# A change to a kernel

A Trainium2 kernel in Tile for eight cores. Each change is traced through the code before it is run; then its result is given, and at the end why.

## The reference

~~~python
import numpy as np
import jax
import jax.numpy as jnp
def _softmax(x, axis=-1):
    return jax.nn.softmax(x, axis=axis)
def _gelu(x):
    return jax.nn.gelu(x, approximate=True)
def _silu(x):
    return jax.nn.silu(x)
def _sigmoid(x):
    return jax.nn.sigmoid(x)
def _layernorm(x, axis=-1, eps=1e-05):
    m = jnp.mean(x, axis=axis, keepdims=True)
    v = jnp.var(x, axis=axis, keepdims=True)
    return (x - m) / jnp.sqrt(v + eps)
def _scatter_add(tgt, idx, src, axis=0):
    return tgt.at[idx].add(src)
def _segment_sum(src, seg, n):
    return jax.ops.segment_sum(src, seg, n)
kernel_name = 'mk_macaron_d1_jaxref_r8_c54fbb'
def setup_float32(seed: int=0):
    np.random.seed(seed)
    _w = jnp.asarray
    def _L0_attn_setup():
        import jax, jax.numpy as jnp
        import numpy as np
        key = jax.random.key(0)
        ks = jax.random.split(key, 5)
        B, T, D = (4, 512, 128)
        x = jax.random.normal(ks[0], (B, T, D), dtype=jnp.float32)
        Wqkv = jax.random.normal(ks[1], (D, 3 * D), dtype=jnp.float32) * D ** (-0.5)
        bqkv = jax.random.normal(ks[2], (3 * D,), dtype=jnp.float32) * 0.02
        Wout = jax.random.normal(ks[3], (D, D), dtype=jnp.float32) * D ** (-0.5)
        bout = jax.random.normal(ks[4], (D,), dtype=jnp.float32) * 0.02
        return {'x': x, 'Wqkv': Wqkv, 'bqkv': bqkv, 'Wout': Wout, 'bout': bout}
    _L0_attn_in = _L0_attn_setup()
    def _L0_ffn_setup():
        import jax, jax.numpy as jnp
        import numpy as np
        N_EMBD = 128
        NUM_EXPERTS = 8
        TOP_K = 2
        D_FF = 4 * N_EMBD
        B, S = (4, 256)
        key = jax.random.key(0)
        ks = jax.random.split(key, 7)
        scale = lambda fan_in: 1.0 / np.sqrt(fan_in)
        x = jax.random.normal(ks[0], (B, S, N_EMBD), dtype=jnp.float32)
        W_router = jax.random.normal(ks[1], (N_EMBD, NUM_EXPERTS), dtype=jnp.float32) * scale(N_EMBD)
        b_router = jnp.zeros((NUM_EXPERTS,), dtype=jnp.float32)
        W1 = jax.random.normal(ks[2], (NUM_EXPERTS, N_EMBD, D_FF), dtype=jnp.float32) * scale(N_EMBD)
        b1 = jnp.zeros((NUM_EXPERTS, D_FF), dtype=jnp.float32)
        W2 = jax.random.normal(ks[3], (NUM_EXPERTS, D_FF, N_EMBD), dtype=jnp.float32) * scale(D_FF)
        b2 = jnpp = jnp.zeros((NUM_EXPERTS, N_EMBD), dtype=jnp.float32)
        return {'x': x, 'W_router': W_router, 'b_router': b_router, 'W1': W1, 'b1': b1, 'W2': W2, 'b2': b2}
    _L0_ffn_in = _L0_ffn_setup()
    _d = {'L0_attn_x': _L0_attn_in['x'], 'L0_attn_Wqkv': _L0_attn_in['Wqkv'], 'L0_attn_bqkv': _L0_attn_in['bqkv'], 'L0_attn_Wout': _L0_attn_in['Wout'], 'L0_attn_bout': _L0_attn_in['bout'], 'L0_ffn_W_router': _L0_ffn_in['W_router'], 'L0_ffn_b_router': _L0_ffn_in['b_router'], 'L0_ffn_W1': _L0_ffn_in['W1'], 'L0_ffn_b1': _L0_ffn_in['b1'], 'L0_ffn_W2': _L0_ffn_in['W2'], 'L0_ffn_b2': _L0_ffn_in['b2']}
    _x0 = _d['L0_attn_x']
    _d['L0_attn_x'] = jax.random.normal(jax.random.fold_in(jax.random.key(0), 1), (4, 512, 128), dtype=_x0.dtype)
    del _x0
    return _d
def reference_float32(L0_attn_x, L0_attn_Wqkv, L0_attn_bqkv, L0_attn_Wout, L0_attn_bout, L0_ffn_W_router, L0_ffn_b_router, L0_ffn_W1, L0_ffn_b1, L0_ffn_W2, L0_ffn_b2):
    def _L0_attn_ref(x, Wqkv, bqkv, Wout, bout):
        import jax, jax.numpy as jnp
        import numpy as np
        qkv = jnp.einsum('btd,de->bte', x, Wqkv) + bqkv
        q, k, v = jnp.split(qkv, 3, axis=-1)
        q = q / jnp.linalg.norm(q, axis=-1, keepdims=True)
        k = k / jnp.linalg.norm(k, axis=-1, keepdims=True)
        kv = jnp.sum(k * v, axis=-2, keepdims=True)
        out = q * kv
        return jnp.einsum('btd,de->bte', out, Wout) + bout
    def _L0_ffn_ref(x, W_router, b_router, W1, b1, W2, b2):
        import jax, jax.numpy as jnp
        import numpy as np
        N_EMBD = 128
        NUM_EXPERTS = 8
        TOP_K = 2
        D_FF = 4 * N_EMBD
        B, S = (4, 256)
        Bv, Sv, D = x.shape
        flat_x = x.reshape(-1, D)
        T = flat_x.shape[0]
        logits = flat_x @ W_router + b_router
        top_vals, top_idx = jax.lax.top_k(logits, TOP_K)
        neg_inf = jnp.full_like(logits, -jnp.inf)
        sparse_logits = neg_inf.at[jnp.arange(T)[:, None], top_idx].set(top_vals)
        router_weights = jax.nn.softmax(sparse_logits, axis=-1)
        final_output = jnp.zeros_like(flat_x)
        for e in range(NUM_EXPERTS):
            expert_mask = jnp.any(top_idx == e, axis=-1)
            h = jax.nn.relu(flat_x @ W1[e] + b1[e])
            y = h @ W2[e] + b2[e]
            w = router_weights[:, e] * expert_mask.astype(x.dtype)
            final_output = final_output + y * w[:, None]
        return final_output.reshape(Bv, Sv, D)
    x = L0_attn_x
    x = x + 0.5 * _L0_ffn_ref(_layernorm(x, axis=-1), L0_ffn_W_router, L0_ffn_b_router, L0_ffn_W1, L0_ffn_b1, L0_ffn_W2, L0_ffn_b2)
    x = x + _L0_attn_ref(_layernorm(x, axis=-1), L0_attn_Wqkv, L0_attn_bqkv, L0_attn_Wout, L0_attn_bout)
    x = x + 0.5 * _L0_ffn_ref(_layernorm(x, axis=-1), L0_ffn_W_router, L0_ffn_b_router, L0_ffn_W1, L0_ffn_b1, L0_ffn_W2, L0_ffn_b2)
    return x
_drawn_inputs = setup_float32
def setup_float32(seed=0):
    import zlib
    import numpy as np
    out = dict(_drawn_inputs(seed))
    spreads = {'L0_ffn_b_router': (0.0, 0.1), 'L0_ffn_b1': (0.0, 0.1), 'L0_ffn_b2': (0.0, 0.1)}
    factors = {'L0_attn_bqkv': 2.812}
    for name, (base, spread) in spreads.items():
        noise = np.random.default_rng([zlib.crc32(name.encode()), seed]).standard_normal(out[name].shape)
        drawn = base * np.exp(spread * noise) if base else spread * noise
        out[name] = jnp.asarray(drawn.astype(out[name].dtype))
    for name, factor in factors.items():
        out[name] = (out[name] * factor).astype(out[name].dtype)
    return out
def setup_inputs():
    return {k: jnp.asarray(v).astype(jnp.bfloat16) for k, v in setup_float32(0).items()}
def reference(**inputs):
    out = reference_float32(**{k: v.astype(jnp.float32) for k, v in inputs.items()})
    return jax.tree.map(lambda v: v.astype(jnp.bfloat16), out)
~~~

## The kernel

This version passes the check below.

~~~python
from concourse import mybir, bass
from concourse.libnrt import PhysicalAddress, get_dma_mask_from_physical, logical_to_physical_core_id
from concourse.masks import make_identity
BF = mybir.dt.bfloat16
F32 = mybir.dt.float32
ET = mybir.EngineType
POOL = ET.Pool
SP = ET.SP
A = mybir.ActivationFunctionType
ALU = mybir.AluOpType
AX = mybir.AxisListType
ALL = [list(range(8))]
E, D, FF, C = 8, 128, 512, 4
RESERVE = {"H": 3, "Y": 2, "S": 1, "T": 1, "U": 1, "O": 1, "B": 1, "F": 1}
BIAS = (4000, 0)
PEN = (0, 0)
OFF = {}
DELTA = {}
FORCE = {}
SEED, NOISE, LOOK = 1, 0, 250
ORDER = (
    "5D 15P 16P 0D 6D 17D 53P 7A 9D 55P 14A 8A 54D 12A 10P 13G 57P 56A 11D 1P 59P 29D 58A 3D 2D 39P 40P 30D 4D 31A 60D 61P 41A 36A 18P 38A 74P 32A 37G 33D "
    "62A 63P 19D 42P 65P 75D 64A 71P 34P 67P 66A 20D 35D 86P 21D 72D 76P 22A 77P 87A 136P 23D 43D 73P 24D 78A 44D 80P 25D 26G 45D 68A 83P 97D 79P 98D 84A "
    "88P 137D 89P 81A 27P 85P 99D 154P 46A 102D 82P 90A 101D 139P 47D 28D 155A 92P 48D 100D 104P 50G 151P 93D 140A 91P 49D 138P 94A 103D 51P 148P 152A 105D "
    "69P 52D 95P 106D 149A 96P 162D 169P 142P 107D 70A 141P 170D 131G 143A 108P 111D 150P 112D 163D 109A 145P 115G 113A 110P 166D 114A 144P 146A 116D 156P "
    "164D 118A 147P 117D 157P 168D 120A 153P 119D 121A 165D 158A 122P 159A 123D 160P 167D 124G 161P 125D 171D 126A 129P 132D 130A 195G 172P 133D 127A 175D "
    "128A 134P 173A 176D 135D 177A 179G 174P 200D 178A 210P 201D 180D 202A 204D 211A 189D 203A 182A 212P 181D 205P 209A 193P 207A 206D 190A 213D 208G 194D "
    "223P 184A 214D 183D 191A 244P 215D 185A 192A 224D 216A 186P 241P 245A 229P 187D 242A 217D 225P 188G 218D 238P 219D 230A 220G 243P 196D 249D 247P 246A "
    "226P 197D 239A 221P 255D 198P 235P 222D 227A 199D 231P 240P 260D 236A 270P 261D 254D 256P 262A 248P 264D 232P 271A 251D 263A 269A 272P 267A 265P 233A "
    "237P 268G 273D 266D 228P 274D 295P 275D 253D 301P 276A 234P 296A 277D 257D 292P 302A 278D 297P 279D 280G 250D 286P 293A 313D 303P 252D 287A 281P 294P "
    "315D 283P 282D 312D 288P 284A 289P 310D 316P 298P 290A 285P 317D 304P 258D 299A 291P 309D 259G 305A 300P 311D 306A 307P 314D 308P 318D 319G "
)
BB2 = 0
STEP, ZT = 390, 3
NACC = (2, 1, 1, 1)
LN2 = 0.6931471805599453
def input_shard_spec():
    return {"L0_attn_x": ("core_a", ("core_b", "hbm"), None)}
def peer(arm, r):
    lg = arm.logical
    ph = logical_to_physical_core_id(lg - lg % 8 + r, arm.node_id_4, trn_type="TRN2")
    pa = PhysicalAddress.from_phys(ph)
    return pa.pnc, pa.rid, get_dma_mask_from_physical(arm.pa.phys, ph)
def quarters(m):
    bits = [i for i in range(16) if m >> i & 1]
    k = len(bits) // 4
    return [sum(1 << i for i in bits[j * k:(j + 1) * k]) for j in range(4)]
LAT = {
    "P": {"P": 0, "A": 197, "D": 197, "G": 300},
    "A": {"P": 187, "A": 150, "D": 152, "G": 160},
    "D": {"P": 181, "A": 128, "D": 127, "G": 155},
    "G": {"P": 190, "A": 150, "D": 160, "G": 96},
}
WARM_AT, THROTTLE_AT = 4990, 8400
def pe_time(cols, t):
    if t < WARM_AT:
        return cols * 0.833
    if t < THROTTLE_AT:
        return cols * 0.4167 + 2.5 * max(1, cols // 128)
    return cols * 0.516
class Plan:
    def __init__(self, pools):
        self.ops = []
        self.pools = pools
        self.users = {}
        self.base = 0
        self.tag = ''
        self.accs = {}
        self.acc = {}
    def op(self, engs, fn, deps=(), rel=0, alloc=None, use=(), extra=0, bias=0, chain=None, tail=0):
        i = len(self.ops)
        deps = [d for d in deps if d is not None]
        self.ops.append(dict(tag=self.tag, engs=engs, fn=fn, deps=deps, rel=rel, alloc=alloc, use=list(use), extra=extra, chain=chain, tail=tail, bias=bias + self.base + OFF.get(self.tag, 0)))
        for k in use:
            self.users.setdefault(k, []).append(i)
        return i
    def replay(self):
        ops = self.ops
        free = {e: 0.0 for e in "PADG"}
        done, eng, slot, start, kend = {}, {}, {}, {}, {}
        slots = {p: [(0.0, None)] * k for p, k in self.pools.items()}
        left = {k: len(v) for k, v in self.users.items()}
        accs = {c: [None] * k for c, k in self.accs.items()}
        order = []
        for w in ORDER.split():
            i, e = int(w[:-1]), w[-1]
            o = ops[i]
            t = max([o["rel"], free[e]] + [done[d] + LAT[eng[d]][e] + ops[d]["extra"] + (79 if e == "D" and o["use"] and eng[d] == "D" else 0) for d in o["deps"]])
            if o["chain"]:
                v = accs[o["chain"]]
                j = min(range(len(v)), key=lambda j: -1 if v[j] is None else done[v[j]])
                self.acc[i] = (j, v[j] is None)
                t = max(t, 0 if v[j] is None else done[v[j]] + 206)
                v[j] = i
            if o["alloc"]:
                p, k = o["alloc"]
                st, si = min((s[0], j) for j, s in enumerate(slots[p]) if s[1] is None)
                t = max(t, st)
                slots[p][si] = (0.0, k)
                slot[k] = (p, si)
            d = o["engs"][e]
            d = d[0] if isinstance(d, tuple) else d
            start[i], eng[i] = t, e
            done[i] = free[e] = t + (pe_time(d, t) if e == "P" else d)
            for k in o["use"]:
                left[k] -= 1
                kend[k] = max(kend.get(k, 0), done[i])
                if left[k] == 0:
                    p, j = slot[k]
                    slots[p][j] = (kend[k] + 187, None)
            order.append(i)
        assert len(order) == len(ops)
        order.sort(key=lambda i: (start[i], done[i]))
        return order, start, done, eng, slot
    def run(self):
        ops = self.ops
        n = len(ops)
        succ = [[] for _ in range(n)]
        for i, o in enumerate(ops):
            for d in o["deps"]:
                succ[d].append(i)
        def dur(i, e, t):
            v = ops[i]["engs"][e]
            v = v[0] if isinstance(v, tuple) else v
            return pe_time(v, t) if e == "P" else v
        def pen(i, e):
            v = ops[i]["engs"][e]
            return v[1] if isinstance(v, tuple) else 0
        bl = [0.0] * n
        for i in reversed(range(n)):
            o = ops[i]
            best = min(dur(i, e, 1e9) for e in o["engs"])
            tail = 0
            for s in succ[i]:
                lat = min(LAT[e][f] for e in o["engs"] for f in ops[s]["engs"])
                tail = max(tail, lat + bl[s])
            bl[i] = best + o["extra"] + tail + o["tail"]
        bl = [b + o["bias"] for b, o in zip(bl, ops)]
        z = SEED
        for i in range(n):
            bl[i] += DELTA.get(i, 0)
            z = (z * 1103515245 + 12345) & 0x7fffffff
            bl[i] += NOISE * (z / 0x7fffffff - 0.5)
        free = {e: 0.0 for e in "PADG"}
        done, eng, slot, start = {}, {}, {}, {}
        slots = {p: [(0.0, None)] * k for p, k in self.pools.items()}
        left = {k: len(v) for k, v in self.users.items()}
        accs = {c: [None] * k for c, k in self.accs.items()}
        kend = {}
        need = [len(o["deps"]) for o in ops]
        ready = [i for i in range(n) if not need[i]]
        rtime = {}
        order = []
        while ready:
            cand = []
            for i in ready:
                o = ops[i]
                si, st = None, 0.0
                if o["alloc"]:
                    p = o["alloc"][0]
                    fr = [(s[0], j) for j, s in enumerate(slots[p]) if s[1] is None]
                    if len(fr) < RESERVE[o["alloc"][1][0]]:
                        continue
                    st, si = min(fr)
                engs = (FORCE[i],) if i in FORCE and FORCE[i] in o["engs"] else o["engs"]
                for e in engs:
                    r = rtime.get((i, e))
                    if r is None:
                        r = max([o["rel"]] + [done[d] + LAT[eng[d]][e] + ops[d]["extra"] + (79 if e == "D" and o["use"] and eng[d] == "D" else 0) for d in o["deps"]])
                        rtime[i, e] = r
                    t = max(r, st, free[e])
                    if o["chain"]:
                        t = max(t, min(-1 if d is None else done[d] + 206 for d in accs[o["chain"]]))
                    cand.append((t, t + dur(i, e, t), i, e, si))
            assert cand, "no operation can run"
            best = {}
            for c in cand:
                if c[2] not in best or c[1] + pen(c[2], c[3]) < best[c[2]][1] + pen(c[2], best[c[2]][3]):
                    best[c[2]] = c
            picks = []
            for e in "PADG":
                ce = [c for c in best.values() if c[3] == e]
                if not ce:
                    continue
                m = min(c[0] for c in ce)
                top = max((c for c in ce if c[0] <= m + LOOK), key=lambda c: (bl[c[2]], -c[2]))
                fill = [c for c in ce if c[1] <= top[0] + 30 and c[2] != top[2]]
                if top[0] > m and fill:
                    top = max(fill, key=lambda c: (bl[c[2]], -c[2]))
                picks.append(top)
            t, f, i, e, si = min(picks, key=lambda c: (c[0], -bl[c[2]]))
            o = ops[i]
            ready.remove(i)
            for j in succ[i]:
                need[j] -= 1
                if not need[j]:
                    ready.append(j)
            start[i], done[i], eng[i], free[e] = t, f, e, f
            if o["chain"]:
                v = accs[o["chain"]]
                j = min(range(len(v)), key=lambda j: -1 if v[j] is None else done[v[j]])
                self.acc[i] = (j, v[j] is None)
                v[j] = i
            if o["alloc"]:
                p, k = o["alloc"]
                slots[p][si] = (0.0, k)
                slot[k] = (p, si)
            for k in o["use"]:
                left[k] -= 1
                kend[k] = max(kend.get(k, 0), f)
                if left[k] == 0:
                    p, j = slot[k]
                    slots[p][j] = (kend[k] + 187, None)
            order.append(i)
        assert len(order) == n
        order.sort(key=lambda i: (start[i], done[i]))
        return order, start, done, eng, slot
def kernel(tc, ins, outs):
    nc = tc.nc
    x = ins["L0_attn_x"]
    out = outs[0]
    with (
        tc.sbuf_pool(name="cst", bufs=1) as cst,
        tc.psum_pool(name="ps", bufs=1) as psp,
    ):
        cnt = [0]
        def sb(shape, dt, name):
            cnt[0] += 1
            return cst.tile(shape, dt, name=f"{name}_{cnt[0]}")
        xa = sb([128, 2, D], BF, "xa")
        xb = [xa[:, t, :] for t in range(2)]
        w1 = sb([128, E, FF], BF, "w1")
        w1p = sb([128, E, FF], BF, "w1p")
        w2 = sb([128, E, C * D], BF, "w2")
        wr = sb([128, E], BF, "wr")
        wrh = sb([128, E], BF, "wrh")
        wrl = sb([128, E], BF, "wrl")
        wrf = sb([128, E], F32, "wrf")
        brb = sb([128, E], BF, "brb")
        b2r = sb([E, D], BF, "b2r")
        boutb = sb([128, D], BF, "boutb")
        wqkv = sb([128, 3 * D], BF, "wqkv")
        wqc = sb([128, 3 * D], BF, "wqc")
        bqb = sb([128, 3 * D], BF, "bqb")
        wout = sb([128, D], BF, "wout")
        nc.scalar.preload_act_table_set("natural_log_exp_and_others")
        nc.sync.dma_start(out=xa[:, 0, :], in_=x[0].rearrange("(p i) d -> i p d", i=4))
        for lo, hi in ((0, 1), (1, 2), (2, 3), (3, 4), (4, 5), (5, 6), (6, 7), (7, 8)):
            nc.sync.dma_start(out=w1[:, lo:hi, :], in_=ins["L0_ffn_W1"][lo:hi].rearrange("e d f -> d e f"))
            if lo == 3:
                nc.sync.dma_start(out=xa[:, 1, :], in_=x[1].rearrange("(p i) d -> i p d", i=4))
        for lo, hi in ((0, 1), (1, 2), (2, 4), (4, 6), (6, 7), (7, 8)):
            nc.sync.dma_start(out=w2[:, lo:hi, :], in_=ins["L0_ffn_W2"][lo:hi].rearrange("e (p c) d -> p e (c d)", c=C))
        nc.sync.dma_start(out=wqkv[:], in_=ins["L0_attn_Wqkv"][:, :])
        nc.sync.dma_start(out=bqb[:], in_=ins["L0_attn_bqkv"][:].unsqueeze(0).to_broadcast([128, 3 * D]))
        nc.sync.dma_start(out=wout[:], in_=ins["L0_attn_Wout"][:, :])
        nc.sync.dma_start(out=boutb[:], in_=ins["L0_attn_bout"][:].unsqueeze(0).to_broadcast([128, D]))
        ident = sb([128, 128], BF, "ident")
        idf = sb([128, 128], F32, "idf")
        msub = sb([128, 128], BF, "msub")
        cen = sb([128, 128], BF, "cen")
        warm = sb([128, 512], BF, "warm")
        eps = sb([128, 2], F32, "eps")
        kva = [sb([128, 4], F32, "kva") for t in range(2)]
        gat = [sb([128, 2, 4, D], BF, "gat") for t in range(2)]
        yo = [sb([128, D], BF, "yo") for t in range(2)]
        plan = Plan({"G": 7})
        op = plan.op
        where = {}
        tiles = {}
        scratch = psp.tile([128, 512], F32, name="scratch", offset=7 * 2048)
        def ps(k):
            if k not in tiles:
                bf = k[0] == "T"
                tiles[k] = psp.tile([128, 1024 if bf else 512], BF if bf else F32, name=f"ps{k}", offset=2048 * where[k][1])
            return tiles[k][:, 0:128] if k[0] in "TYOBF" else tiles[k][:]
        def evac(e, dst, src):
            if e == "A":
                nc.scalar.copy(dst, src)
            else:
                nc.vector.tensor_copy(dst, src)
        def mm(o, l, r, start=True, stop=True):
            nc.tensor.matmul(o, l, r, start=start, stop=stop)
        T_W1 = [2805, 3217, 3614, 4034, 4875, 5297, 5694, 6114]
        T_X = [2250, 4311]
        T_B1, T_BR = 4900, 5750
        T_W2 = [6522, 6919, 7713, 7713, 8507, 8507, 8904, 9301]
        T_QKV, T_WR, T_SM = 9614, 4200, 6200
        folded = [None] * E
        keyc = [0]
        def key(p):
            keyc[0] += 1
            return f"{p}{keyc[0]}"
        def fold(e):
            k = key("H")
            m = op({"P": 512}, lambda _: mm(ps(k), msub[:], w1[:, e, :]), rel=T_W1[e], alloc=("G", k))
            folded[e] = op({"A": 478, "D": 598}, lambda g: evac(g, w1p[0:127, e, :], ps(k)[0:127, :]), [m], use=[k])
        def fold_router():
            k = key("S")
            ce = op({"D": 102}, lambda _: nc.vector.tensor_scalar(cen[:], ident[:], -1.0 / 128, None, op0=ALU.add), rel=2600)
            m = op({"P": 8}, lambda _: mm(ps(k)[:, 0:E], cen[:], wr[:]), [ce], rel=T_WR, alloc=("G", k))
            a = op({"D": 73}, lambda _: nc.vector.tensor_copy(wrf[:], ps(k)[:, 0:E]), [m], use=[k])
            b = op({"D": 73}, lambda _: nc.vector.tensor_copy(wrh[:], ps(k)[:, 0:E]), [m], use=[k])
            c = op({"D": 77}, lambda _: nc.vector.tensor_tensor(wrl[:], ps(k)[:, 0:E], wrh[:], op=ALU.subtract), [b], use=[k])
            return a, c, ce
        def fold_qkv():
            k = key("H")
            m = op({"P": 384}, lambda _: mm(ps(k)[:, 0:384], cen[:], wqkv[:]), [wr_ready[2]], rel=T_QKV, alloc=("G", k))
            return op({"A": 371, "D": 465}, lambda g: evac(g, wqc[:], ps(k)[:, 0:384]), [m], use=[k])
        def transposed(src, dep, name, engs={"A": 158, "D": 131}, f32=False, odt=BF):
            k = key("F" if f32 else "T")
            dst = sb([128, D], odt, name)
            m = op({"P": 512 if f32 else 128}, lambda _: nc.tensor.transpose(ps(k), src, (idf if f32 else ident)[:]), dep, alloc=("G", k))
            return dst, op(engs, lambda g: evac(g, dst[:], ps(k)), [m], use=[k])
        def head(xin, dep, rel=0, f32=False):
            s = {}
            st = sb([128, 6], F32, "st")
            mv = sb([128, 2], F32, "mv")
            sc = sb([128, 4], F32, "sc")
            fb = sb([128, D], BF, "fb")
            a = op({"D": 202}, lambda _: nc.vector.bn_stats(st[:], xin), dep, rel=rel)
            b = op({"D": 75}, lambda _: nc.vector.bn_aggr(mv[:], st[:]), [a])
            c = op({"A": 188}, lambda _: nc.scalar.activation(sc[:, 0:1], mv[:, 1:2], A.Ln, bias=eps[:, 0:1]), [b])
            d = op({"A": 94}, lambda _: nc.scalar.activation(fb[:, 127:128], sc[:, 0:1], A.Exp, scale=0.5), [c])
            f = op({"D": 190}, lambda _: nc.vector.tensor_scalar(fb[:, 0:127], xin[:, 0:127], mv[:, 0:1], None, op0=ALU.subtract), [b])
            s["fT"], s["fTi"] = transposed(fb[:], [d, f], "fT")
            h = op({"A": 94}, lambda _: nc.scalar.activation(sc[:, 2:3], sc[:, 0:1], A.Exp, scale=-0.5), [c])
            h2 = op({"G": 175}, lambda _: nc.gpsimd.tensor_scalar(sc[:, 3:4], sc[:, 2:3], 0.5, None, op0=ALU.mult), [h])
            g = op({"A": 94}, lambda _: nc.scalar.activation(sc[:, 1:2], sc[:, 0:1], A.Exp, scale=0.5), [c])
            if f32:
                rT, rTi = transposed(xin, dep, "rT", {"A": 158, "D": 198}, True, F32)
            else:
                r0 = op({"P": 1}, lambda _: None, dep, rel=rel)
                rT, rTi = transposed(xin, [r0], "rT")
            k = key("S")
            def logits(_):
                q = ps(k)[:, 0:E]
                if f32:
                    mm(q, rT[:], wrf[:])
                else:
                    mm(q, rT[:], wrh[:], True, False)
                    mm(q, rT[:], wrl[:], False, True)
            lg = op({"P": 120}, logits, [rTi, *wr_ready[:2]], alloc=("G", k))
            lt = sb([128, E], F32, "lt")
            top = sb([128, 8], F32, "top")
            nv = sb([128, 1], F32, "nv")
            ex = sb([128, E], F32, "ex")
            mk = sb([128, E], F32, "mk")
            sm = sb([128, 1], F32, "sm")
            w = sb([128, E], F32, "w")
            wb = sb([128, E], BF, "wb")
            q0 = op({"D": 138}, lambda _: nc.vector.scalar_tensor_tensor(lt[:], brb[:], sc[:, 1:2], ps(k)[:, 0:E], op0=ALU.mult, op1=ALU.add), [lg, g], rel=T_BR, use=[k])
            q1 = op({"D": 73}, lambda _: nc.vector.max(out=top[:], in_=lt[:]), [q0])
            q2 = op({"D": 130}, lambda _: nc.vector.tensor_scalar(nv[:], top[:, 0:1], sc[:, 2:3], -1.0, op0=ALU.mult, op1=ALU.mult), [q1, h])
            q3 = op({"A": 287}, lambda _: nc.scalar.activation(ex[:], lt[:], A.Exp, bias=nv[:], scale=sc[:, 2:3]), [q2])
            q4 = op({"D": 138}, lambda _: nc.vector.scalar_tensor_tensor(mk[:], lt[:], top[:, 1:2], ex[:], op0=ALU.is_ge, op1=ALU.mult, accum_out=sm[:]), [q3])
            q4 = op({"D": 75}, lambda _: nc.vector.reciprocal(sm[:], sm[:]), [q4])
            q5 = op({"D": 194}, lambda _: nc.vector.tensor_scalar(w[:], mk[:], sm[:], sc[:, 3:4], op0=ALU.mult, op1=ALU.mult), [q4, h2])
            q6 = op({"G": 280}, lambda _: nc.gpsimd.tensor_scalar(wb[:], mk[:], sm[:], 0.5, op0=ALU.mult, op1=ALU.mult), [q4], bias=BB2)
            k2 = key("T")
            wt = sb([E, D], BF, "wt")
            q7 = op({"P": 128}, lambda _: nc.tensor.transpose(ps(k2)[0:E, :], wb[:], ident[:]), [q6], alloc=("G", k2), bias=BB2)
            q8 = op({"A": 158, "D": 131}, lambda g: evac(g, wt[:], ps(k2)[0:E, :]), [q7], use=[k2], bias=BB2)
            s.update(w=w, wi=q5, wt=wt, wti=q8)
            return s
        def moe(s, xin, xdep, yo_, dpen, name, nacc):
            fT, fTi = s["fT"], s["fTi"]
            acc = sb([128, D], F32, "acc")
            accs = [acc] + [sb([128, D], F32, "odd") for _ in range(nacc - 1)]
            plan.accs[name] = nacc
            ops_c = []
            for e in range(E):
                kh, ky = key("H"), key("Y")
                h = sb([128, C, 128], BF, "h")
                wv = w1p[:, e, :].rearrange("d (p c) -> d c p", c=C)
                def up(_, kh=kh, wv=wv):
                    for c in range(C):
                        mm(ps(kh)[:, c * 128:(c + 1) * 128], wv[:, c, :], fT[:])
                def relu(g, kh=kh, h=h):
                    hv = h[:].rearrange("p c t -> p (c t)")
                    if g == "A":
                        nc.scalar.activation(hv, ps(kh), A.Relu)
                    else:
                        nc.vector.tensor_scalar(hv, ps(kh), 0.0, None, op0=ALU.max)
                def down(_, ky=ky, h=h, e=e):
                    for c in range(C):
                        mm(ps(ky), h[:, c, :], w2[:, e, c * D:(c + 1) * D], c == 0, c == C - 1)
                a = op({"P": 512}, up, [fTi, folded[e]], rel=T_B1, alloc=("G", kh))
                if e < E - 1:
                    b = op({"A": 478, "D": (598, dpen)}, relu, [a], use=[kh])
                    c_ = op({"P": 512}, down, [b], rel=T_W2[e], alloc=("G", ky))
                else:
                    def half(g, i, kh=kh, h=h):
                        hv = h[:, 2 * i:2 * i + 2, :].rearrange("p c t -> p (c t)")
                        if g == "A":
                            nc.scalar.activation(hv, ps(kh)[:, 256 * i:256 * i + 256], A.Relu)
                        else:
                            nc.vector.tensor_scalar(hv, ps(kh)[:, 256 * i:256 * i + 256], 0.0, None, op0=ALU.max)
                    def dhalf(i, ky=ky, h=h, e=e):
                        for c in (2 * i, 2 * i + 1):
                            mm(ps(ky), h[:, c, :], w2[:, e, c * D:(c + 1) * D], c == 0, c == C - 1)
                    b0 = op({"A": 265, "D": 331}, lambda g: half(g, 0), [a], use=[kh])
                    b1_ = op({"A": 265, "D": 331}, lambda g: half(g, 1), [a], use=[kh])
                    c0 = op({"P": 256}, lambda _: dhalf(0), [b0], rel=T_W2[e], alloc=("G", ky))
                    c_ = op({"P": 256}, lambda _: dhalf(1), [b1_, c0])
                ops_c.append((e, c_, ky))
            members = []
            def comb(i, e, ky):
                wv_ = s["w"][:, e:e + 1]
                j, first = plan.acc[i]
                if first and j:
                    nc.vector.tensor_scalar(accs[j][:], ps(ky), wv_, None, op0=ALU.mult)
                else:
                    nc.vector.scalar_tensor_tensor(accs[j][:], ps(ky), wv_, xin if first else accs[j][:], op0=ALU.mult, op1=ALU.add)
            def bias2(i, kb):
                j, first = plan.acc[i]
                if first and j:
                    nc.vector.tensor_copy(accs[j][:], ps(kb))
                else:
                    nc.vector.tensor_tensor(accs[j][:], ps(kb), xin if first else accs[j][:], op=ALU.add)
            for e, c_, ky in ops_c[:-1]:
                i = len(plan.ops)
                members.append(op({"D": 263}, lambda _, i=i, e=e, ky=ky: comb(i, e, ky), [c_, s["wi"], xdep], use=[ky], chain=name, tail=(7 - e) * STEP))
            kb = key("B")
            bm = op({"P": 128}, lambda _: mm(ps(kb), s["wt"][:], b2r[:]), [s["wti"]], rel=T_SM, alloc=("G", kb))
            i = len(plan.ops)
            members.append(op({"D": 202}, lambda _, i=i: bias2(i, kb), [bm, xdep], use=[kb], chain=name, tail=ZT * STEP))
            if nacc == 2:
                members = [op({"D": 202}, lambda _: nc.vector.tensor_tensor(acc[:], accs[1][:], acc[:], op=ALU.add), members)]
            e, c_, ky = ops_c[-1]
            dst = yo_[:] if yo_ is not None else acc[:]
            fin = op({"D": 263}, lambda _: nc.vector.scalar_tensor_tensor(dst, ps(ky), s["w"][:, e:e + 1], acc[:], op0=ALU.mult, op1=ALU.add), [c_] + members, use=[ky])
            return acc, fin
        def attn(cc, t, acc, fin):
            xT, xTi = transposed(acc[:], [fin], "xT", {"A": 158, "D": 198}, True)
            ku = key("U")
            m = op({"P": 384}, lambda _: mm(ps(ku)[:, 0:384], xT[:], wqc[:]), [xTi, qkv_ready], alloc=("G", ku))
            bs = sb([128, 6], F32, "bs")
            mv = sb([128, 2], F32, "mva")
            sc = sb([128, 4], F32, "sca")
            ss = sb([128, 2], F32, "ss")
            rr = sb([128, 2], F32, "rr")
            rkb = sb([128, 1], BF, "rkb")
            kb = sb([128, D], BF, "kb")
            vb = sb([128, D], BF, "vb")
            qb = sb([128, D], BF, "qb")
            jk = sb([128, D], BF, "jk")
            jq = sb([128, D], BF, "jq")
            P = sb([128, D], BF, "P")
            x1o = sb([128, D], F32, "x1o")
            a = op({"D": 202}, lambda _: nc.vector.bn_stats(bs[:], acc[:]), [fin])
            b = op({"D": 75}, lambda _: nc.vector.bn_aggr(mv[:], bs[:]), [a])
            c = op({"A": 188}, lambda _: nc.scalar.activation(sc[:, 0:1], mv[:, 1:2], A.Ln, bias=eps[:, 0:1]), [b])
            s_ = op({"A": 94}, lambda _: nc.scalar.activation(sc[:, 1:2], sc[:, 0:1], A.Exp, scale=0.5), [c])
            ve = op({"G": 175}, lambda _: nc.gpsimd.tensor_scalar(sc[:, 3:4], mv[:, 1:2], 1e-5, None, op0=ALU.add), [b])
            def affine(dst, j):
                return lambda _: nc.vector.scalar_tensor_tensor(dst[:], bqb[:, j * D:(j + 1) * D], sc[:, 1:2], ps(ku)[:, j * D:(j + 1) * D], op0=ALU.mult, op1=ALU.add)
            k_ = op({"D": 263}, affine(kb, 1), [m, s_], use=[ku])
            v_ = op({"D": 263}, affine(vb, 2), [m, s_], use=[ku])
            sq = op({"A": 293}, lambda _: nc.scalar.activation(jk[:], kb[:], A.Square, accum_out=ss[:, 0:1]), [k_])
            p_ = op({"D": 135}, lambda _: nc.vector.tensor_tensor(P[:], kb[:], vb[:], op=ALU.mult), [k_, v_])
            l_ = op({"A": 188}, lambda _: nc.scalar.activation(rr[:, 0:1], ss[:, 0:1], A.Ln, scale=sc[:, 3:4]), [sq, ve])
            r_ = op({"A": 94}, lambda _: nc.scalar.activation(rkb[:], rr[:, 0:1], A.Exp, scale=-0.5), [l_])
            kk = key("S")
            kv = op({"P": 60}, lambda _: mm(ps(kk)[:, 0:1], P[:], rkb[:]), [p_, r_], alloc=("G", kk))
            cp = op({"D": 65}, lambda _: nc.vector.tensor_copy(kva[t][:, 0:1], ps(kk)[:, 0:1]), [kv], use=[kk])
            xc = op({"G": 400}, lambda _: exchange(cc, t), [cp], extra=90)
            q_ = op({"D": 263}, affine(qb, 0), [m, s_], use=[ku])
            qs = op({"A": 293}, lambda _: nc.scalar.activation(jq[:], qb[:], A.Square, accum_out=ss[:, 1:2]), [q_])
            ql = op({"A": 94}, lambda _: nc.scalar.activation(rr[:, 1:2], ss[:, 1:2], A.Ln), [qs])
            qe = op({"A": 94}, lambda _: nc.scalar.activation(rr[:, 1:2], rr[:, 1:2], A.Exp, scale=-0.5), [ql])
            qT, qTi = transposed(qb[:], [q_], "qT")
            xo = op({"G": 381}, lambda _: nc.gpsimd.tensor_tensor(x1o[:], acc[:], boutb[:], op=ALU.add), [fin])
            kvs = sb([128, 1], F32, "kvs")
            wos = sb([128, D], BF, "wos")
            x2 = sb([128, D], F32, "x2")
            g1 = op({"D": 73}, lambda _: nc.vector.tensor_reduce(kvs[:], kva[t][:], axis=AX.X, op=ALU.add), [xc])
            g2 = op({"D": 163}, lambda _: nc.vector.tensor_scalar(wos[:], wout[:], kvs[:], None, op0=ALU.mult), [g1])
            ko = key("O")
            g3 = op({"P": 128}, lambda _: mm(ps(ko), qT[:], wos[:]), [g2, qTi], alloc=("G", ko))
            g4 = op({"D": 263}, lambda _: nc.vector.scalar_tensor_tensor(x2[:], ps(ko), rr[:, 1:2], x1o[:], op0=ALU.mult, op1=ALU.add), [g3, qe, xo], use=[ko])
            return x2, g4
        def exchange(cc, t):
            for arm in tc.SwitchCoreId([POOL], n=512):
                r = arm.logical % 8
                trs = []
                taken = 0
                for j in range(3):
                    dst = r - r % 4 + (r % 4 + j + 1) % 4
                    pid, rid, m = peer(arm, dst)
                    free = [i for i in range(16) if (m & ~taken) >> i & 1][:4]
                    mask = sum(1 << i for i in free)
                    taken |= mask
                    trs.append(bass.RemoteDMATransfer(
                        srcs=[bass.Src(kva[t][:, 0:1])],
                        dsts=[bass.Dst(kva[t][:, j + 1:j + 2], rid=rid, pnc=pid, write_sem=cc.sems[t].sem)],
                        dma_engine_mask=mask))
                cc.remote_dma_fused(trs)
            cc.wait_inc(cc.sems[t], 12, acquire=[kva[t][:, 1:4]])
        def send_out(cc, t):
            for arm in tc.SwitchCoreId([POOL, SP], n=512):
                r = arm.logical % 8
                pid, rid, m = peer(arm, 0)
                q, g = r % 4, r // 4
                cc.remote_dma_fused([
                    bass.RemoteDMATransfer(
                        srcs=[bass.Src(yo[t][32 * i:32 * i + 32, :])],
                        dsts=[bass.Dst(gat[t][32 * q:32 * q + 32, g, i, :], rid=rid, pnc=pid, write_sem=cc.sems[2 + t].sem)],
                        dma_engine_mask=mk)
                    for i, mk in enumerate(quarters(m))])
                if r == 0:
                    cc.wait_inc(cc.sems[2 + t], 4 * 16 + 4 * 8, acquire=[gat[t][:]])
                    for g in range(2):
                        nc.sync.dma_start(
                            out=out[2 * g + t].rearrange("(p i) d -> p (i d)", i=4),
                            in_=gat[t][:, g].rearrange("p i d -> p (i d)"))
        with tc.collective(replica_groups=ALL, shared_outs=[kva[0][:, 1:4], kva[1][:, 1:4], gat[0][:], gat[1][:]], sems=4) as cc:
            plan.base = BIAS[0]
            wr_ready = fold_router()
            s1 = []
            for t in range(2):
                plan.base = BIAS[t]
                plan.tag = f"h1{t}"
                s1.append(head(xb[t], [], rel=T_X[t]))
            plan.base = BIAS[0]
            plan.tag = "fold"
            for e in range(E):
                fold(e)
            qkv_ready = fold_qkv()
            x2 = []
            for t in range(2):
                plan.base = BIAS[t]
                plan.tag = f"m1{t}"
                acc, fin = moe(s1[t], xb[t], None, None, PEN[0], f"m1{t}", NACC[t])
                plan.tag = f"at{t}"
                x2.append(attn(cc, t, acc, fin))
            for t in range(2):
                plan.base = BIAS[t]
                plan.tag = f"h2{t}"
                s2 = head(x2[t][0][:], [x2[t][1]], f32=True)
                plan.tag = f"m2{t}"
                _, fin = moe(s2, x2[t][0][:], x2[t][1], yo[t], PEN[1], f"m2{t}", NACC[2 + t])
                op({"G": 300}, lambda _, t=t: send_out(cc, t), [fin], extra=5000)
            order, start, done, eng, slot = plan.replay() if ORDER else plan.run()
            where.update(slot)
            print("PLAN end", max(done.values()), "busy", {e: round(sum(done[i] - start[i] for i in order if eng[i] == e)) for e in "PADG"})
            for i in order:
                print("PLANROW", eng[i], round(start[i]), round(done[i] - start[i]))
            pe = [i for i in order if eng[i] == "P"]
            gap = {}
            prev = 450.0
            for i in pe:
                room = start[i] - prev
                if prev < WARM_AT:
                    gap[i] = int(room / 107)
                elif room > 150:
                    gap[i] = int((room - 60) * 0.9 / pe_time(128, prev))
                prev = max(done[i], prev)
            with tc.manual_schedule(engines={ET.PE, ET.Activation, ET.DVE, ET.Pool, ET.SP}):
                make_identity(nc, ident[:])
                nc.gpsimd.affine_select(out=msub[:], in_=ident[:], compare_op=ALU.not_equal, fill=-1.0, base=-127,
                                        pattern=[[0, 128]], channel_multiplier=1)
                nc.gpsimd.dma_start(out=wr[:], in_=ins["L0_ffn_W_router"][:, :])
                nc.gpsimd.dma_start(out=w1p[127:128, :, :], in_=ins["L0_ffn_b1"][:, :].unsqueeze(0))
                nc.gpsimd.dma_start(out=brb[:], in_=ins["L0_ffn_b_router"][:].unsqueeze(0).to_broadcast([128, E]))
                nc.gpsimd.dma_start(out=b2r[:], in_=ins["L0_ffn_b2"][:, :])
                nc.gpsimd.tensor_copy(idf[:], ident[:])
                nc.vector.memset(warm[:], 0.0)
                nc.vector.memset(eps[:, 0:1], 1e-5)
                nc.vector.memset(eps[:, 1:2], -LN2)
                for i in order:
                    for _ in range(gap.get(i, 0)):
                        mm(scratch[:, 0:128], warm[:, 0:128], warm[:, 0:128])
                    plan.ops[i]["fn"](eng[i])
~~~

## The check

Each version is built for the chip and then run in the instruction-level simulator with its race detector on. The run must end, and the outputs must be finite and agree with the reference within bounds. A version can fail by a data race, a semaphore race, a deadlock, NaN or inf, wrong values, a read of memory that it has not written, or a refusal by the build. The simulator fills memory that was never written with NaN and refuses most reads of bytes that still belong to an earlier tile. Tile gives a tile its slot at its first write; tiles of one tag take their slots in the order in which the code first writes them, while other ready work may be reordered; a deadlock over slots is found when the kernel is built. The race detector takes semaphore waits and drains, with what follows from them, as order. Queue order serves between TensorE's matmuls and transposes, except in the row-tile case below; on another engine it does not order a compute instruction's write after an earlier compute instruction's read, whatever the distance. It also counts as data races, when nothing orders them, two engines on one PSUM bank and 32-partition quadrant, reads included; two matmuls from different row tiles of one tiling mode into one bank and quadrant; and two Pool instructions in which different Q7 cores both read or both write the same 16 partitions, the cores being counted from each operand's start partition. A wait on an engine's compute instruction covers its earlier compute instructions. Most reads of SBUF or PSUM bytes last written under another tensor's name are refused, padding included.

## Change 1, to the kernel above

~~~diff
--- before.py
+++ after.py
@@ -237,7 +237,7 @@
         wrl = sb([128, E], BF, "wrl")
         wrf = sb([128, E], F32, "wrf")
         brb = sb([128, E], BF, "brb")
-        b2r = sb([E, D], BF, "b2r")
+        b2r = sb([128, D], BF, "b2r")
         boutb = sb([128, D], BF, "boutb")
         wqkv = sb([128, 3 * D], BF, "wqkv")
         wqc = sb([128, 3 * D], BF, "wqc")
@@ -261,6 +261,8 @@
         cen = sb([128, 128], BF, "cen")
         warm = sb([128, 512], BF, "warm")
         eps = sb([128, 2], F32, "eps")
+        wbs = sb([128, 4, 128], BF, "wbs")
+        wts = []
         kva = [sb([128, 4], F32, "kva") for t in range(2)]
         gat = [sb([128, 2, 4, D], BF, "gat") for t in range(2)]
         yo = [sb([128, D], BF, "yo") for t in range(2)]
@@ -310,7 +312,7 @@
         def transposed(src, dep, name, engs={"A": 158, "D": 131}, f32=False, odt=BF):
             k = key("F" if f32 else "T")
             dst = sb([128, D], odt, name)
-            m = op({"P": 512 if f32 else 128}, lambda _: nc.tensor.transpose(ps(k), src, (idf if f32 else ident)[:]), dep, alloc=("G", k))
+            m = op({"P": 256 if f32 else 128}, lambda _: nc.tensor.transpose(ps(k), src, (idf if f32 else ident)[:]), dep, alloc=("G", k))
             return dst, op(engs, lambda g: evac(g, dst[:], ps(k)), [m], use=[k])
         def head(xin, dep, rel=0, f32=False):
             s = {}
@@ -348,7 +350,7 @@
             mk = sb([128, E], F32, "mk")
             sm = sb([128, 1], F32, "sm")
             w = sb([128, E], F32, "w")
-            wb = sb([128, E], BF, "wb")
+            wb = wbs[:, len(wts), :]
             q0 = op({"D": 138}, lambda _: nc.vector.scalar_tensor_tensor(lt[:], brb[:], sc[:, 1:2], ps(k)[:, 0:E], op0=ALU.mult, op1=ALU.add), [lg, g], rel=T_BR, use=[k])
             q1 = op({"D": 73}, lambda _: nc.vector.max(out=top[:], in_=lt[:]), [q0])
             q2 = op({"D": 130}, lambda _: nc.vector.tensor_scalar(nv[:], top[:, 0:1], sc[:, 2:3], -1.0, op0=ALU.mult, op1=ALU.mult), [q1, h])
@@ -356,11 +358,12 @@
             q4 = op({"D": 138}, lambda _: nc.vector.scalar_tensor_tensor(mk[:], lt[:], top[:, 1:2], ex[:], op0=ALU.is_ge, op1=ALU.mult, accum_out=sm[:]), [q3])
             q4 = op({"D": 75}, lambda _: nc.vector.reciprocal(sm[:], sm[:]), [q4])
             q5 = op({"D": 194}, lambda _: nc.vector.tensor_scalar(w[:], mk[:], sm[:], sc[:, 3:4], op0=ALU.mult, op1=ALU.mult), [q4, h2])
-            q6 = op({"G": 280}, lambda _: nc.gpsimd.tensor_scalar(wb[:], mk[:], sm[:], 0.5, op0=ALU.mult, op1=ALU.mult), [q4], bias=BB2)
+            q6 = op({"G": 280}, lambda _: nc.gpsimd.tensor_scalar(wb[:, 0:E], mk[:], sm[:], 0.5, op0=ALU.mult, op1=ALU.mult), [q4], bias=BB2)
             k2 = key("T")
-            wt = sb([E, D], BF, "wt")
-            q7 = op({"P": 128}, lambda _: nc.tensor.transpose(ps(k2)[0:E, :], wb[:], ident[:]), [q6], alloc=("G", k2), bias=BB2)
-            q8 = op({"A": 158, "D": 131}, lambda g: evac(g, wt[:], ps(k2)[0:E, :]), [q7], use=[k2], bias=BB2)
+            wt = sb([128, D], BF, "wt")
+            wts.append(wt)
+            q7 = op({"P": 128}, lambda _: nc.tensor.transpose(ps(k2), wb, ident[:]), [q6], alloc=("G", k2), bias=BB2)
+            q8 = op({"A": 158, "D": 131}, lambda g: evac(g, wt[:], ps(k2)), [q7], use=[k2], bias=BB2)
             s.update(w=w, wi=q5, wt=wt, wti=q8)
             return s
         def moe(s, xin, xdep, yo_, dpen, name, nacc):
@@ -563,9 +566,11 @@
                 nc.gpsimd.dma_start(out=wr[:], in_=ins["L0_ffn_W_router"][:, :])
                 nc.gpsimd.dma_start(out=w1p[127:128, :, :], in_=ins["L0_ffn_b1"][:, :].unsqueeze(0))
                 nc.gpsimd.dma_start(out=brb[:], in_=ins["L0_ffn_b_router"][:].unsqueeze(0).to_broadcast([128, E]))
-                nc.gpsimd.dma_start(out=b2r[:], in_=ins["L0_ffn_b2"][:, :])
+                nc.gpsimd.dma_start(out=b2r[0:E, :], in_=ins["L0_ffn_b2"][:, :])
                 nc.gpsimd.tensor_copy(idf[:], ident[:])
                 nc.vector.memset(warm[:], 0.0)
+                nc.vector.memset(b2r[:], 0.0)
+                nc.vector.memset(wbs[:], 0.0)
                 nc.vector.memset(eps[:, 0:1], 1e-5)
                 nc.vector.memset(eps[:, 1:2], -LN2)
                 for i in order:
~~~

### Trace

1. The diff in its order.
 - `b2r` grows from `[E, D]` to `[128, D]`; both are 256 bytes per partition.
 - A new SBUF tile `wbs` `[128, 4, 128]` bf16 and a Python list `wts`.
 - `transposed`: the planned cost of an fp32 transpose goes from 512 to 256 columns; no instruction changes.
 - `head`: `wb` becomes the slice `wbs[:, len(wts), :]`.
 - `q6` writes `wb[:, 0:E]`; `wt` becomes `[128, D]`; `q7` transposes 128x128 into the whole `ps(k2)`; `q8` evacuates all of it.
 - Prologue: the DMA writes `b2r[0:E, :]`; two Vector memsets are added, on `b2r[:]` and `wbs[:]`.

2. `b2r`, `wbs` and `wt` sizes. SBUF reserves a tile's bytes on all partitions, so `b2r` and `wt` cost the same as before. `wbs` adds 4 x 128 x 2 = 1024 bytes, while the four old `wb` tiles disappear. Growth is under 1 KiB, so no sum is needed.

3. The changed cost and `replay()`. Are the operation numbers still those in `ORDER`? `op` is called the same number of times in the same sequence: `q6`, `q7` and `q8` are edited in place and nothing is added. So `len(order) == len(ops)` holds.
 Only times move. `replay` walks `ORDER` with `start = max(...)` over dependencies, engine and slot times, so a producer always starts earlier than its consumer. A new slot owner starts no earlier than `kend[k] + 187`, after the last use of the old one.
 The final `order.sort(key=lambda i: (start[i], done[i]))` therefore keeps every dependency and every bank handover. Which bank `min(...)` picks can differ, but the number of free banks at each position of `ORDER` does not depend on times, so `min` never meets an empty list because of this edit. The gap matmuls go to `scratch` at bank 7, outside the seven planned ones. Nothing breaks here.

4. The index `len(wts)`. First call, `head` for h10: `len(wts)` is 0, `wb = wbs[:, 0, :]`, then `wts.append(wt)`. The h11 call gets 1, the h20 call 2, the last, h21, gets 3. Four slices, four users, no overlap. The lambdas of `q6` and `q7` close over the local `wb` of their own call, a fixed slice. No index reaches 4.

5. Legality of the transpose path. `q7`: `nc.tensor.transpose(ps(k2), wb, ident[:])`, where `ps` of a "T" key returns `[:, 0:128]` of a bf16 PSUM tile, the input is `[128, 128]` bf16 and `ident` is bf16 128x128. The output has unit step, an even count of 128 and a bank-aligned start, so each 2-byte pair is an aligned word, the form in which the Trainium skill's PSUM page says each element lands at its own address.
 `q8` reads 128 partitions of what `q7` wrote, on A or D, into `wt[:]` bf16 in SBUF. All of that is written before it is read.

6. Who writes all of `wb`? `q6` writes columns 0..7 only; `q7` reads columns 0..127. The line `nc.vector.memset(wbs[:], 0.0)` stands in the prologue ahead of the loop over `order`, so columns 8..127 hold zeros under the same tile name. The GpSimd write of columns 0..7 overlaps the memset's bytes on another engine; Tile follows write-after-write and read-after-write over tile accesses and makes the semaphores, as it must for `warm`, `eps` and `ident`, which carry no explicit wait either. So row k of `wt` is expert k's halved weight for k below 8 and zero for k from 8 to 127. No NaN enters.

7. The matmul `mm(ps(kb), s["wt"][:], b2r[:])` now contracts over 128 partitions: stationary `[128, 128]`, moving `[128, 128]`, output `[128, 128]` fp32 in one bank. Rows 8..127 add 0 x 0, provided `b2r` is zero there. The memset gives that. With `b2r[0:8]` holding the eight rows of `L0_ffn_b2`, the result would equal the old one.

8. Does `b2r[0:8]` hold those rows when the matmul reads it? The prologue lines, in their order:
 - `nc.gpsimd.dma_start(out=b2r[0:E, :], in_=ins["L0_ffn_b2"][:, :])`
 - `nc.gpsimd.tensor_copy(idf[:], ident[:])`
 - `nc.vector.memset(warm[:], 0.0)`
 - `nc.vector.memset(b2r[:], 0.0)`

 The memset covers partitions 0..127, which include 0..7, and it comes after the DMA in the code. Dependencies are recorded in the order in which instructions are traced, so this is a write after a write: the memset waits for the DMA and then replaces its data. No later line writes `b2r`; a search for `b2r` finds only the declaration, this DMA, this memset and the read in `bm`. After the prologue all 128 rows are zero.

9. Could the pair be a race instead? That would need the DMA and the memset to be unordered. `manual_schedule` fixes the order on each engine; the body shows no hand-written wait for any DMA, for example on `wr`, `w1p` or `brb`, whose consumers run on PE and DVE, so the waits must come from Tile's access tracking. The overlap of `b2r[0:8]` falls under the same tracking. The two writes are ordered, in the wrong direction.

10. Effect, run through. For t = 0 in the first feed-forward block, `bm` multiplies weights by zeros and gives 0 in its bank. `bias2` then adds 0 (or starts an accumulator from `xin`, or from a copy of 0). The sum of 0.5 * w_e * b2[e] over the two chosen experts is missing.
 The check's `setup_float32` sets `'L0_ffn_b2': (0.0, 0.1)`, so `b2` is drawn with standard deviation 0.1 and is not zero. With weights that sum to 1 over two experts, the missing term is about 0.5 * 0.1 * 0.7 to 0.5 * 0.1, or 0.035 to 0.05 per element.
 The second block loses the same kind of term, often with the same experts, and the attention and second router see a shifted `x`. The total is near 0.05 to 0.1 on nearly every output element, against bf16 rounding of about 0.004 for values near 1. Tokens close to a tie in the second router can also change experts.

11. Does any remaining place fail earlier? `wbs` is memset after nothing that wrote it, so the same mistake does not recur there: `q6` comes later in the loop. The two added Vector memsets have neighbours `warm` and `eps` on distinct tiles. The memset of `b2r` waits on a DMA whose issue depends only on the Pool queue, which waits on nothing from Vector at that point, so there is no cycle. The collectives, their semaphores and `shared_outs` are untouched.

12. Weighing. The transpose, the index, the zero padding and the replayed plan hold. One fault is certain on every schedule that respects the traced order: the zero fill of `b2r[:]` lands after the load of `b2r[0:E, :]` and erases the bias. Everything stays finite and ordered, so the forecast is wrong values. The residual doubt is how loose the bounds are against an error of some hundredths.

Verdict before the run: it gives wrong values (chance of passing: 6 in 100).

### Result

The version gave wrong values.

~~~text
AssertionError: relative error 7.049259e-02 > 2e-2
assert 0.07049259459013242 < 0.02
~~~

## Trying a fix

Step 8 found this fault: `nc.vector.memset(b2r[:], 0.0)` follows the DMA into `b2r[0:E, :]` and erases the expert biases. The message's relative error 7.049259e-02 against 2e-2 agrees in size with step 10's missing term. The zero fill has to be traced before the load.

~~~diff
--- before.py
+++ after.py
@@ -567,8 +567,8 @@
                 nc.gpsimd.dma_start(out=w1p[127:128, :, :], in_=ins["L0_ffn_b1"][:, :].unsqueeze(0))
                 nc.gpsimd.dma_start(out=brb[:], in_=ins["L0_ffn_b_router"][:].unsqueeze(0).to_broadcast([128, E]))
+                nc.vector.memset(b2r[:], 0.0)
                 nc.gpsimd.dma_start(out=b2r[0:E, :], in_=ins["L0_ffn_b2"][:, :])
                 nc.gpsimd.tensor_copy(idf[:], ident[:])
                 nc.vector.memset(warm[:], 0.0)
-                nc.vector.memset(b2r[:], 0.0)
                 nc.vector.memset(wbs[:], 0.0)
                 nc.vector.memset(eps[:, 0:1], 1e-5)
~~~

With the memset traced first, the load waits for it and rows 0 to 7 of `b2r` keep the biases, while rows 8 to 127 stay zero. The Pool queue now waits on one Vector memset that depends on nothing, so no cycle arises. The instruction count and the space stay the same. The remaining risk is a second fault hidden behind the wrong values, such as a shifted bank choice in the replayed plan; the completed run makes that unlikely. Chance of passing: 93 in 100.

The patched version passed the check.

The pass confirms that the order of the zero fill and the load was the fault, and that no second one hid behind it in the simulator; the patched version was not run on a chip. The patch cures the fault and keeps the whole change. The load, and `nc.gpsimd.tensor_copy(idf[:], ident[:])` behind it on the Pool queue, now come after one Vector memset. At the head of the `manual_schedule` body the memset would serve as well.

## Why change 1 failed

Tile orders two overlapping writes as the code traces them, so the later write decides what the bytes hold; an order between them prevents the race and does not make it the right order. The rule comes from Tile's tracking of write-after-write. Before the change `b2r` had `E` rows, the load filled them all, and no second write existed. A chip would give the same wrong values, because the program itself orders the erasure (not run).

The trace in hindsight. The forecast was right, by the real cause, and step 8 decided it. Step 10's estimate recounts: 0.5 * 0.1 * 0.7 is 0.035, and 0.5 * 0.1 is 0.05. Step 9 rested on Tile's tracking inside `manual_schedule`, whose workings are not printed; both runs agree with it, since neither reports a race and swapping the two writes brings the values right. The first result also settles step 12's doubt about the bounds: the limit is 2e-2. What steps 3 to 6 examine, the plan, the index, the transpose and the zero padding, stands unchanged in the patched version, which passed. The trace named no second fault, and none appeared.

To carry over. When a tile that a DMA fills in part is widened and zero-filled, check that the fill of the whole tile is traced before the load; under Tile a later fill is ordered after the load and erases it.
